# A change to a kernel

A Trainium2 kernel in raw Bass. Each change is traced through the code before it is run; then its result is given, and at the end why.

## The inputs

From the reference program:

~~~python
kernel_name = 'mk_hybrid_d1_jaxref_r8_850f54'
~~~

The reference program's inputs, by name, type and shape:

~~~text
L0_attn_a_x: float32 [2, 1024, 128]
L0_attn_a_norm_w: float32 [128]
L0_attn_a_in_w: float32 [512, 128]
L0_attn_a_in_b: float32 [512]
L0_attn_a_dwa_k: float32 [256, 1, 4]
L0_attn_a_dwa_b: float32 [256]
L0_attn_a_A: float32 [256, 16]
L0_attn_a_Bm: float32 [16, 256]
L0_attn_a_sym_k: float32 [256, 1, 9]
L0_attn_a_sym_b: float32 [256]
L0_attn_a_pw_w: float32 [256, 256]
L0_attn_a_pw_b: float32 [256]
L0_attn_a_ha_w: float32 [128, 256]
L0_attn_a_ha_b: float32 [128]
L0_attn_a_hb_w: float32 [128, 256]
L0_attn_a_hb_b: float32 [128]
L0_attn_a_fuse_w: float32 [256, 256]
L0_attn_a_fuse_b: float32 [256]
L0_attn_a_out_w: float32 [128, 256]
L0_attn_a_out_b: float32 [128]
L0_attn_b_qkv_w: float32 [384, 128]
L0_attn_b_qkv_b: float32 [384]
L0_attn_b_out_w: float32 [128, 128]
L0_attn_b_out_b: float32 [128]
L0_ffn_fast_b: float32 [16, 16]
L0_ffn_w_fc: float32 [512, 128]
L0_ffn_w_proj: float32 [128, 512]
L0_ffn_u: float32 [512, 16]
L0_ffn_v: float32 [16, 128]
L0_ffn_gate: float32 []
~~~

## The kernel

This version passes the check below. Parts that the changes do not touch are left out, as marked.

~~~python
import itertools
from contextlib import ExitStack
import concourse.bass as bass
from concourse import mybir
F32 = mybir.dt.float32
F32R = mybir.dt.float32r
ALU = mybir.AluOpType
ACT = mybir.ActivationFunctionType
AX = mybir.AxisListType
P = 128
B, L, D = 2, 1024, 128
NT = B * L // P
BT = L // P
CH = 512
NCH = B * L // CH
TC = CH // P
DI = 2 * D
KC = DI // P
DS = 16
DC = 4
KS = 9
PAD = 4
LP = L + 2 * PAD
HID = 512
KH = HID // P
RANK = 16
H, HD = 16, 8
QH = 4
GQ = H // QH
NQ = B * GQ
PARTS = 2
RJ = 2
HALF = 64
SHIFT_ROW = HALF - PARTS
NBUF = 3
NV = 2
VW = 32
VPAD = 16
VB = VPAD + VW
EPS_LN, EPS_RMS = 1e-5, 1e-6
SCALE = float(HD) ** -0.5
# ... lines 42 to 45 left out
O_BANK = 2
MBANKS = ((4, 5), (6, 7))
HT = QH * TC
# ... lines 49 to 73 left out
    return exps, turned_max, units, turned_o
E_EXP, E_TURN_MAX, M_UNIT, M_TURN_O = plan()
PROJECT_AT = (2, 3)
# ... lines 77 to 92 stand in the diff
    return EBANKS[slot % len(EBANKS)]
def m_banks(slot):
    return MBANKS[slot % 2]
def build(nc, ins, out):
# ... lines 97 to 99 left out
    with ctx:
        def sb(name, shape, dt=F32):
            return ctx.enter_context(nc.sbuf_tensor(name, shape, dt))
        def sem(name):
            return ctx.enter_context(nc.semaphore(name))
# ... lines 105 to 109 left out
        bm_n = sb("bm_n", [DS, DI])
        pw_n = sb("pw_n", [P, KC, DI])
        a_n = sb("a_n", [P, KC, DS])
        kdwa = sb("kdwa", [P, KC, DC])
        ksym = sb("ksym", [P, KC, KS])
# ... lines 115 to 118 left out
        u_n = sb("u_n", [P, KH, RANK])
        v_n = sb("v_n", [RANK, D])
        fb_n = sb("fb_n", [RANK, RANK])
        gate_n = sb("gate_n", [RANK, 1])
        vec_n = sb("vec_n", [NVEC, P])
# ... lines 124 to 126 left out
        ident = sb("ident", [P, P])
        vcol = sb("vcol", [P, NVEC])
        in_T = sb("in_T", [P, 4, D])
        hh_T = sb("hh_T", [P, 4, P])
        fu_T = sb("fu_T", [P, 2, DI])
        ob_T = sb("ob_T", [P, ROW_B + NVEC])
        vec_p = sb("vec_p", [NVEC, P])
        att_T = sb("att_T", [P, 4, P])
        u_T = sb("u_T", [RANK, HID])
        wp_T = sb("wp_T", [P, KH, D])
        fc_T = sb("fc_T", [P, HID])
# ... lines 138 to 144 stand in the diff
        v2 = sb("v2", [P, KC])
        v3 = sb("v3", [P, 1])
        w1 = sb("w1", [P, 1])
        cb = sb("cb", [P, KC])
        tern_fc = sb("tern_fc", [P, KH, D])
        tern_lo = sb("tern_lo", [P, HID])
        tern_pr = sb("tern_pr", [P, HID])
# ... lines 152 to 154 left out
        xr = sb("xr", [P, NT, D])
        h = sb("h", [P, NT, D])
        hT = sb("hT", [P, B * L])
        gate = sb("gate", [P, B, KC, L])
        val = sb("val", [P, B, KC, LP])
        acc = sb("acc", [P, B, KC, L])
        us = sb("us", [P, B, LP])
        st = sb("st", [P, 4, NT, 6])
        mv = sb("mv", [P, 4, NT, 2])
        small = sb("small", [P, 4, 8, NT])
        xr_c = sb("xr_c", [P, NT])
# ... lines 166 to 177 left out
        o_rc = sb("o_rc", [P, TC, QH, 2])
        attn = sb("attn", [P, NQ, HD, QH * BT])
        relu = gate_f[:, 0:NR * CH].rearrange("p (i c) -> p i c", i=NR)
# ... lines 181 to 188 stand in the diff
        ps = [ctx.enter_context(nc.psum_tensor(f"ps{i}", [P, 2 * CH], F32)) for i in range(4)]
        def bank(i):
# ... lines 191 to 198 stand in the diff
        s_w_in, s_w_taps, s_w_mix, s_vec = sem("s_w_in"), sem("s_w_taps"), sem("s_w_mix"), sem("s_vec")
        s_w_tern, s_w_ffn, s_w_att = sem("s_w_tern"), sem("s_w_ffn"), sem("s_w_att")
        ident_zero, ident_ready, pads_ready = sem("ident_zero"), sem("ident_ready"), sem("pads_ready")
# ... lines 202 to 215 stand in the diff
        qk_in = [sem(f"qk_in{r}") for r in range(NBUF)]
        shift_in, v4_ready = sem("shift_in"), sem("v4_ready")
        e_mm, e_read, pv_mm = sem("e_mm"), sem("e_read"), sem("pv_mm")
# ... lines 219 to 223 left out
        out_dst = out.rearrange("b (i p) d -> p (b i) d", p=P)
        vectors = [(at, v.rearrange("(m p) -> m p", p=P)) for at, v in (
# ... lines 226 to 240 stand in the diff
                sp.dma_start(dst, src).then_inc(s_w_taps, 16)
            sp.dma_start(wfc_n[:, :, :], wfc_d.rearrange("(m p) d -> p m d", p=P)).then_inc(s_w_tern, 16)
            sp.dma_start(wpr_n[:, :], wproj_d).then_inc(s_w_tern, 16)
            for dst, src in ((pw_n[:, :, :], pw_w.rearrange("(k p) c -> p k c", p=P)), (hb_n[:, :], hb_w),
                             (ha_n[:, :], ha_w), (fu_n[:, :, :], fuse_w.rearrange("(k p) c -> p k c", p=P)),
                             (ow_n[:, :], out_w), (bm_n[:, :], Bm_d)):
                sp.dma_start(dst, src).then_inc(s_w_mix, 16)
            sp.dma_start(u_n[:, :, :], u_d.rearrange("(m p) r -> p m r", p=P)).then_inc(s_w_ffn, 16)
# ... lines 249 to 261 stand in the diff
                    sp.wait_ge(wide_read, WIDE_QK + 2 * c + w + 1)
                    for i in range(PARTS):
                        sp.dma_start(scr[i, :, :, :].rearrange("x j t -> (x j) t"),
# ... lines 265 to 321 left out
        def _(pool):
# ... lines 323 to 326 left out
            for w in range(3):
                src = qkv_w.rearrange("(h w d) e -> w h d e", w=3, d=HD)[w]
# ... lines 329 to 331 left out
            pool.dma_start(ob_bc[:, :], out_b.rearrange("(a d) -> a d", a=1).broadcast_to([P, D])).then_inc(s_w_att, 16)
            src = qkv_b.rearrange("(a h w d) -> w a h d", a=1, w=3, d=HD)[2].broadcast_to([P, H, HD])
            pool.dma_start(bv_bc[:, :].rearrange("p (h d) -> p h d", d=HD), src).then_inc(s_w_att, 16)
# ... lines 335 to 344 stand in the diff
            for i in range(NT):
                pool.tensor_scalar(xr[:, i, :], x[:, i, :], xr_c[:, i:i + 1], small[:, 0, 6, i:i + 1],
                                   ALU.mult, ALU.add).then_inc(xr_step, 1)
            pool.wait_ge(s_w_att, 16 * 7)
# ... lines 349 to 360 stand in the diff
            pool.wait_ge(v4_zero, NV)
            for r in range(NBUF):
# ... lines 363 to 390 left out
                if n + 1 < NQ:
                    split_shift(2 * n + 2)
# ... lines 393 to 400 stand in the diff
                c = i % NCH
                act.wait_ge(turn_mm, i + 1)
                act.activation(hT[:, c * CH:(c + 1) * CH], bank(i % 2), ACT.Copy).then_inc(turned, 1)
            def ev(k, dst, src, func=ACT.Copy, **kw):
                act.wait_ge(setup_mm, k)
# ... lines 406 to 416 stand in the diff
                for at, (q, m) in enumerate(IN_ORDER):
                    i = WIDE_IN + b * len(IN_ORDER) + at
                    act.wait_ge(wide_mm, i + 1)
                    src, bias = bank(2 + i % 4), vcol[:, IN_B + m:IN_B + m + 1]
                    if m < KC:
                        act.activation(gate[:, b, m, q * CH:(q + 1) * CH], src, ACT.Sigmoid,
                                       bias=bias).then_inc(wide_read, 1)
# ... lines 424 to 454 stand in the diff
            for w in range(2):
                act.wait_ge(setup_mm, 6)
# ... lines 457 to 493 stand in the diff
            def first_parts(c):
                for w in range(2):
# ... lines 496 to 501 left out
            def rectify(c, wide0, sq0):
                for m in range(KH):
# ... lines 504 to 506 left out
                        act.wait_ge(sq_ready, sq0 + n - NR + 1)
                    act.activation(relu[:, n % NR, :], bank(2 + i % 4), ACT.Relu).then_inc(wide_read, 1)
# ... lines 509 to 516 stand in the diff
            rectify(1, WIDE_F1, 0)
            turn_copy(TURN_F1 + 3)
            stds(2, 0)
# ... lines 520 to 576 left out
        def _(dve):
            steps = [0]
            def settled(ins):
                steps[0] += 1
                ins.then_inc(dve_step, 1)
                dve.wait_ge(dve_step, steps[0])
# ... lines 583 to 597 left out
            def norm(f, c):
                lo, hi = TC * c, TC * (c + 1)
                dve.wait_ge(std_ready, VAR0[f] + c + 1)
                settled(dve.reciprocal(small[:, f, 2, lo:hi], small[:, f, 1, lo:hi]))
                settled(dve.scalar_tensor_tensor(out=small[:, f, 3, lo:hi], in0=mv[:, f, lo:hi, 0], scalar=-1.0,
                                                 in1=small[:, f, 2, lo:hi], op0=ALU.mult, op1=ALU.mult))
                for i in range(lo, hi):
                    ins = dve.tensor_scalar(h[:, i, :], x[:, i, :], small[:, f, 2, i:i + 1],
# ... lines 606 to 644 stand in the diff
                              apply_absolute_value=True).then_inc(dve_step, 1)
            steps[0] += 1
# ... lines 647 to 662 left out
            dve.wait_ge(dve_step, steps[0])
            dve.tensor_tensor(tern_fc[:, :, :].rearrange("p m d -> p (m d)"),
# ... lines 665 to 713 stand in the diff
                    dve.wait_ge(wide_read, i + 1)
                    if c >= 2 and m == 0:
# ... lines 716 to 721 left out
            def qkv_out(c):
# ... lines 723 to 730 left out
                dve.tensor_tensor(v_tok[:, tiles, :], bank(6 + TOK_V[c] % 2).rearrange("p (i d) -> p i d", d=D),
                                  bv_bc[:, :].unsqueeze(1).broadcast_to([P, TC, D]), ALU.add).then_inc(tok_read, 1)
# ... lines 733 to 747 stand in the diff
            for c in range(NCH):
                if c + 1 < NCH:
# ... lines 750 to 811 left out
                    squares(c + 1, WIDE_F2, TOK_F2)
                take_tokens(TOK_F2, c)
# ... lines 814 to 825 stand in the diff
                for t in range(TC):
                    mm = pe.transpose(bank(i % 2)[:, t * P:(t + 1) * P], src(t), ident[:, :])
                mm.then_inc(turn_mm, 1)
            def turn_h(f, i):
                c = i % NCH
                pe.wait_ge(xn_ready, f * NCH + c + 1)
                turn(i, lambda t: h[:, TC * c + t, :])
            def wide(i, pairs):
                if i >= 4:
                    pe.wait_ge(wide_read, i - 3)
                for k, (w, a) in enumerate(pairs):
                    mm = pe.matmul(bank(2 + i % 4), w, a, start=(k == 0), stop=(k == len(pairs) - 1))
                mm.then_inc(wide_mm, 1)
            def tokens(i, pairs):
                if i >= 2:
                    pe.wait_ge(tok_read, i - 1)
                for t in range(TC):
                    group = pairs(t)
                    for k, (a, w) in enumerate(group):
# ... lines 845 to 865 stand in the diff
                    turn_h(0, TURN_MIX + 2 * b + q)
                for at, (q, m) in enumerate(IN_ORDER):
# ... lines 868 to 876 stand in the diff
                    at = (2 * i + k) * P
                    mm = pe.transpose(bank(2)[:, at:at + P], src[:, k * P:(k + 1) * P], ident[:, :])
            mm.then_inc(setup_mm, 1)
            for a in range(2):
                for o in range(KC):
                    at = a * DI + o * P
                    mm = pe.transpose(bank(3)[:, at:at + P], fu_n[:, o, a * P:(a + 1) * P], ident[:, :])
            mm.then_inc(setup_mm, 1)
            for k in range(KC):
                pe.transpose(bank(4)[:, k * P:(k + 1) * P], ow_n[:, k * P:(k + 1) * P], ident[:, :])
                at = 2 * P + k * DS
                pe.transpose(bank(4)[:, at:at + DS], bm_n[:, k * P:(k + 1) * P], ident[0:DS, 0:DS])
            pe.wait_ge(vec_turned, 1)
            pe.transpose(bank(4)[:, ROW_B:ROW_B + NVEC], vec_p[:, :], ident[0:NVEC, 0:NVEC]).then_inc(setup_mm, 1)
            pe.wait_ge(s_w_att, 16 * 7)
# ... lines 892 to 968 stand in the diff
                    wide(wide0 + KH * c + m, [(fc_T[:, m * P:(m + 1) * P], hT[:, c * CH:(c + 1) * CH])])
            def proj(c, sq0, tok):
# ... lines 971 to 973 left out
            def qk(c):
                pe.wait_ge(turned, TURN_QKV + c + 1)
                for w in range(2):
# ... lines 977 to 983 stand in the diff
            turn_h(1, TURN_F1 + 3)
            fc(2, TURN_F1, WIDE_F1)
# ... lines 986 to 1128 left out
~~~

## The check

Each version is built for the chip and then run in the instruction-level simulator with its race detector on. The run must end, and the outputs must be finite and agree with the reference within bounds. A version can fail by a data race, a semaphore race, a deadlock, NaN or inf, wrong values, a read of memory that it has not written, or a refusal by the build. The simulator fills memory that was never written with NaN and refuses most reads of bytes that still belong to an earlier tile. The race detector takes semaphore waits and drains, with what follows from them, as order. Queue order serves between TensorE's matmuls and transposes, except in the row-tile case below; on another engine it does not order a compute instruction's write after an earlier compute instruction's read, whatever the distance. It also counts as data races, when nothing orders them, two engines on one PSUM bank and 32-partition quadrant, reads included; two matmuls from different row tiles of one tiling mode into one bank and quadrant; and two Pool instructions in which different Q7 cores both read or both write the same 16 partitions, the cores being counted from each operand's start partition. A wait on an engine's compute instruction covers its earlier compute instructions. Most reads of SBUF or PSUM bytes last written under another tensor's name are refused, padding included.

## Change 1, to the kernel above

~~~diff
--- before.py
+++ after.py
@@ -77,16 +77,20 @@
 SHIFT = 16 * PARTS * 2
 LOADS = 16 * 3 * PARTS * 2
 STORED = 16 * 2 * PARTS
-IN_B, SYM_B, DWA_B, PW_B, HA_B, HB_B, FU_B, NORM, BQ, BK = 0, 4, 6, 8, 10, 11, 12, 14, 15, 16
-NVEC = 17
+IN_B, SYM_B, DWA_B, PW_B, HA_B, HB_B, FU_B, NORM, BQ, BK, SYM_X = 0, 4, 6, 8, 10, 11, 12, 14, 15, 16, 17
+QD = P // 4
+NVEC = SYM_X + 4
 ROW_B = 2 * P + KC * DS
 TURN_MIX, TURN_F1, TURN_QKV, TURN_F2 = (NCH * i for i in range(4))
 TOK_MIX, TOK_F1, TOK_V, TOK_AO, TOK_F2 = [0, 1, 2, 3], [4, 5, 7, 9], [6, 8, 10, 11], [12, 13, 14, 15], [16, 17, 18, 19]
-VAR0 = (0, 1, 1 + NCH, 1 + 2 * NCH)
+VAR0 = (0, 2, 2 + NCH, 2 + 2 * NCH)
 WIDE_IN = 0
 IN_ORDER = [(0, 2), (0, 3), (1, 2), (1, 3), (0, 0), (0, 1), (1, 0), (1, 1)]
 WIDE_Y = WIDE_IN + 4 * NCH
 WIDE_F1 = WIDE_Y + KC * NCH
+WBX_READY, CB_READY, WP_READY = 16, 19, 21
+Y_BANKS = (2, 3, 4, 5, 6, 0, 1, 7)
+CONV_BANKS = (0, 1, 6, 7)
 WIDE_QK = WIDE_F1 + KH * NCH
 WIDE_F2 = WIDE_QK + 2 * NCH
 def e_bank(slot):
@@ -138,7 +142,9 @@
         z_s = sb("z_s", [RANK, HID])
         xy = sb("xy", [P, DI + DS])
         y1rep = sb("y1rep", [P, P])
-        wb_T = sb("wb_T", [P, KC, DI])
+        wb_T = sb("wb_T", [P, DI])
+        norm_col = sb("norm_col", [P, 1])
+        eye_q = sb("eye_q", [P, QD])
         g_T = sb("g_T", [P, DI])
         ua = sb("ua", [P, KC, P])
         v1 = sb("v1", [DS, 1])
@@ -181,8 +187,12 @@
         attn_f = attn[:, :, :, :].rearrange("p n d w -> p (n d w)")
         qk_s = [attn_f[:, 0:2 * PARTS * CH], gate_f[:, NR * CH:(NR + 2 * PARTS) * CH]]
         qk_s = [b.rearrange("p (w i c) -> p w i c", w=2, i=PARTS) for b in qk_s]
-        u_rows = h[:, :, :].rearrange("p i d -> p (i d)").rearrange("p (b l) -> p b l", b=B)
-        tap_bufs = [attn_f[:, i * CH:(i + 1) * CH] for i in range(4)]
+        wbx_T = attn_f[:, 0:4 * DI].rearrange("p (r o) -> p r o", r=4)
+        xy_x = attn_f[:, 4 * DI:4 * DI + 4 * P].rearrange("p (r c i) -> p r c i", r=4, c=NCH)
+        at = 4 * DI + 4 * P
+        diag = attn_f[:, at:at + KS * QD].rearrange("p (j i) -> p j i", j=KS)
+        u_q = us[:, :, :].rearrange("p b l -> p (b l)")[:, 0:CH]
+        mixed_q = [acc[:, r // 2, 1, r % 2 * CH:(r % 2 + 1) * CH] for r in range(4)]
         mx = sb("mx", [P, 2, HT])
         nm = sb("nm", [HT, P])
         nm_s = sb("nm_s", [HT, PARTS, P])
@@ -191,8 +201,6 @@
             return ps[i // 2][:, i % 2 * CH:(i % 2 + 1) * CH]
         def pair(i):
             return ps[i // 2][:, :]
-        def tap_buf(j):
-            return tap_bufs[(j - 1) % 4]
         q_scr = nc.dram_tensor("q_scr", [PARTS, B, 2, 2 * GQ * HD, RJ, CH], F32, kind="Internal").ap()
         k_scr = nc.dram_tensor("k_scr", [PARTS, B, 2 * GQ * HD, RJ, 2, CH], F32, kind="Internal").ap()
         s_x = [sem(f"s_x{c}") for c in range(NCH)]
@@ -202,14 +210,14 @@
         vec_turned, consts_ready, v4_zero, v4_ones = sem("vec_turned"), sem("consts_ready"), sem("v4_zero"), sem("v4_ones")
         dve_step, rc_ready, xr_step = sem("dve_step"), sem("rc_ready"), sem("xr_step")
         setup_mm, setup_ev, tern_ready, ua_ready = sem("setup_mm"), sem("setup_ev"), sem("tern_ready"), sem("ua_ready")
-        us_in = [sem(f"us_in{b}") for b in range(B)]
+        s_norm, diag_ready = sem("s_norm"), sem("diag_ready")
         var_ready, std_ready, xn_ready = sem("var_ready"), sem("std_ready"), sem("xn_ready")
         xr_coef, xr_ready = sem("xr_coef"), sem("xr_ready")
         turn_mm, turned = sem("turn_mm"), sem("turned")
         wide_mm, wide_read = sem("wide_mm"), sem("wide_read")
         tok_mm, tok_read = sem("tok_mm"), sem("tok_read")
         u_mm, u_read, conv_done, silu_done = sem("u_mm"), sem("u_read"), sem("conv_done"), sem("silu_done")
-        tap_ready, tap_added = sem("tap_ready"), sem("tap_added")
+        taps_mm, taps_silu = sem("taps_mm"), sem("taps_silu")
         sq_ready = sem("sq_ready")
         part0_ready = sem("part0_ready")
         scr_done = [sem(f"scr_done{i}") for i in range(2)]
@@ -226,15 +234,12 @@
             (IN_B, in_b), (SYM_B, sym_b), (DWA_B, dwa_b), (PW_B, pw_b), (HA_B, ha_b), (HB_B, hb_b), (FU_B, fuse_b),
             (NORM, norm_w))]
         q_k_biases = [(at, qkv_b.rearrange("(a h w d) -> w a h d", a=1, w=3, d=HD)[w]) for at, w in ((BQ, 0), (BK, 1))]
+        sym_x = sym_b.rearrange("(k r i) -> k r i", k=KC, r=4)[KC - 1].unsqueeze(1).broadcast_to([4, NCH, QD])
         block = ctx.enter_context(nc.Block())
         @block.sync
         def _(sp):
             for c in range(NCH):
                 sp.dma_start(x[:, TC * c:TC * c + TC, :], x_src[:, TC * c:TC * c + TC, :]).then_inc(s_x[c], 16)
-            for at, v in vectors[5:]:
-                sp.dma_start(vec_n[at:at + v.shape[0], :], v).then_inc(s_vec, 16)
-            for at, v in q_k_biases:
-                sp.dma_start(vec_n[at:at + 1, :].rearrange("a (h d) -> a h d", d=HD), v).then_inc(s_vec, 16)
             for dst, src in ((ksym[:, :, :], sym_k.rearrange("(k p) o t -> p k (o t)", p=P)),
                              (a_n[:, :, :], A_d.rearrange("(k p) s -> p k s", p=P)),
                              (kdwa[:, :, :], dwa_k.rearrange("(k p) o t -> p k (o t)", p=P))):
@@ -249,13 +254,6 @@
             sp.dma_start(v_n[:, :], v_d).then_inc(s_w_ffn, 16)
             sp.dma_start(fb_n[:, :], fb_d).then_inc(s_w_ffn, 16)
             sp.dma_start(gate_n[:, :], gate_d.broadcast_to([RANK, 1])).then_inc(s_w_ffn, 16)
-            sp.wait_ge(pads_ready, 5)
-            for b in range(B):
-                sp.wait_ge(u_read, 2 * (b + 1))
-                for t in range(DC):
-                    at = PAD + 1 - t
-                    sp.dma_start(us[32 * t:32 * t + 32, b, at:at + L],
-                                 u_rows[32 * t:32 * t + 32, b, :]).then_inc(us_in[b], 16)
             def store_parts(c):
                 b, half = divmod(c, 2)
                 for w, scr in ((0, q_scr[:, b, half, :, :, :]), (1, k_scr[:, b, :, :, half, :])):
@@ -335,10 +333,9 @@
             edges = val[:, :, :, :].rearrange("p b k l -> p (b k) l")
             pool.memset(edges[:, :, 0:PAD], 0.0).then_inc(pads_ready, 1)
             pool.memset(edges[:, :, PAD + L:LP], 0.0).then_inc(pads_ready, 1)
-            pool.memset(us[:, :, :], 0.0).then_inc(pads_ready, 1)
             pool.memset(ua[:, :, :], 0.0).then_inc(pads_ready, 1)
             pool.memset(y1rep[:, :], 0.0).then_inc(pads_ready, 1)
-            pool.wait_ge(s_vec, 16 * 10)
+            pool.wait_ge(s_vec, 16 * 11)
             pool.tensor_copy(vec_p[:, :].rearrange("n (a x j) -> n a j x", a=2, j=RJ),
                              vec_n[:, :].rearrange("n (a j x) -> n a j x", a=2, j=RJ)).then_inc(vec_turned, 1)
             pool.wait_ge(xr_coef, 2)
@@ -349,12 +346,6 @@
             for i in range(NT):
                 pool.wait_ge(xr_step, i + 1)
                 pool.tensor_tensor(xr[:, i, :], xr[:, i, :], ob_bc[:, :], ALU.add).then_inc(xr_ready, 1)
-            for j in range(1, KS):
-                pool.wait_ge(tap_ready, j + 1)
-                if j > 1:
-                    pool.wait_ge(tap_added, j - 1)
-                dst = acc[:, B - 1, KC - 1, CH:L]
-                pool.tensor_tensor(dst, dst, tap_buf(j), ALU.add).then_inc(tap_added, 1)
             pool.wait_ge(tok_read, TOK_MIX[-1] + 1)
             for r in range(NV):
                 pool.memset(v4[r][:, :, :, :], 0.0).then_inc(v4_zero, 1)
@@ -393,8 +384,12 @@
         @block.scalar
         def _(act):
             act.dma_start(in_n[:, :, :], in_w.rearrange("(m p) d -> p m d", p=P)).then_inc(s_w_in, 16)
-            for at, v in vectors[:5]:
+            act.dma_start(norm_col[:, :], norm_w.rearrange("(p a) -> p a", a=1)).then_inc(s_norm, 16)
+            for at, v in vectors:
                 act.dma_start(vec_n[at:at + v.shape[0], :], v).then_inc(s_vec, 16)
+            for at, v in q_k_biases:
+                act.dma_start(vec_n[at:at + 1, :].rearrange("a (h d) -> a h d", d=HD), v).then_inc(s_vec, 16)
+            act.dma_start(vec_n[SYM_X:SYM_X + 4, :].rearrange("r (c i) -> r c i", c=NCH), sym_x).then_inc(s_vec, 16)
             def root(f, lo, hi, k=0):
                 act.activation(small[:, f, k + 1, lo:hi], small[:, f, k, lo:hi], ACT.Sqrt).then_inc(std_ready, 1)
             def turn_copy(i):
@@ -406,11 +401,16 @@
                 act.activation(dst, src, func, **kw).then_inc(setup_ev, 1)
             def flat(w):
                 return w[:, :, :].rearrange("p m o -> p (m o)")
-            act.wait_ge(var_ready, 1)
-            act.activation(small[:, 0, 2:4, :], small[:, 0, 0:2, :], ACT.Sqrt).then_inc(std_ready, 1)
-            ev(1, vcol[:, :], bank(0)[:, 0:NVEC])
-            act.wait_ge(setup_ev, 1)
-            ev(2, flat(in_T), bank(1), ACT.Identity, scale=vcol[:, NORM:NORM + 1])
+            def first_std(b):
+                act.wait_ge(var_ready, b + 1)
+                tiles = slice(BT * b, BT * (b + 1))
+                act.activation(small[:, 0, 2:4, tiles], small[:, 0, 0:2, tiles], ACT.Sqrt).then_inc(std_ready, 1)
+            act.wait_ge(s_norm, 16)
+            ev(1, flat(in_T), bank(1), ACT.Identity, scale=norm_col[:, 0:1])
+            first_std(0)
+            ev(2, vcol[:, :], bank(0)[:, 0:NVEC])
+            first_std(1)
+            act.wait_ge(setup_ev, 2)
             for b in range(B):
                 for q in range(2):
                     turn_copy(TURN_MIX + 2 * b + q)
@@ -424,31 +424,9 @@
                     else:
                         act.activation(val[:, b, m - KC, PAD + q * CH:PAD + (q + 1) * CH], src, ACT.Identity,
                                        bias=bias).then_inc(wide_read, 1)
-            def causal_out(b):
-                for q in range(2):
-                    act.wait_ge(u_mm, 2 * b + q + 1)
-                    act.activation(u_rows[:, b, q * CH:(q + 1) * CH], bank(6 + q), ACT.Copy).then_inc(u_read, 1)
-            def tap(j):
-                k, src = KC - 1, val[:, B - 1, KC - 1, j + CH:j + L]
-                if j == 0:
-                    act.activation(acc[:, B - 1, k, CH:L], src, ACT.Identity, scale=ksym[:, k, 0:1],
-                                   bias=vcol[:, SYM_B + k:SYM_B + k + 1]).then_inc(tap_ready, 1)
-                else:
-                    if j > 4:
-                        act.wait_ge(tap_added, j - 4)
-                    act.activation(tap_buf(j), src, ACT.Identity, scale=ksym[:, k, j:j + 1]).then_inc(tap_ready, 1)
             def silu(b):
-                for k in range(KC):
-                    if (b, k) == (B - 1, KC - 1):
-                        act.wait_ge(tap_added, KS - 1)
-                        act.wait_ge(conv_done, 2 * KC * B - 1)
-                    else:
-                        act.wait_ge(conv_done, 2 * (KC * b + k + 1))
-                    act.activation(acc[:, b, k, :], acc[:, b, k, :], ACT.Silu).then_inc(silu_done, 1)
-            act.wait_ge(pads_ready, 5)
-            act.wait_ge(s_w_taps, 16 * 3)
-            act.wait_ge(wide_read, WIDE_IN + 8 * B)
-            causal_out(0)
+                act.wait_ge(conv_done, 2 * (b + 1))
+                act.activation(acc[:, b, 0, :], acc[:, b, 0, :], ACT.Silu).then_inc(silu_done, 1)
             ev(3, flat(hh_T), bank(2))
             ev(4, flat(fu_T), bank(3))
             ev(5, ob_T[:, :], bank(4)[:, 0:ROW_B + NVEC])
@@ -457,37 +435,40 @@
                 act.activation(att_T[:, w, :].rearrange("p (a x j) -> p a j x", a=2, j=RJ),
                                bank(5)[:, w * P:(w + 1) * P].rearrange("p (a j x) -> p a j x", a=2, j=RJ), ACT.Copy)
             ev(6, flat(att_T)[:, 2 * P:4 * P], bank(5)[:, 2 * P:4 * P])
-            tap(0)
-            tap(1)
-            causal_out(1)
-            tap(2)
-            ev(7, u_T[:, :], bank(6)[0:RANK, :])
-            ev(8, flat(wp_T), bank(7))
+            for r in range(4):
+                act.wait_ge(taps_mm, 1)
+                act.activation(mixed_q[r], bank(CONV_BANKS[r]), ACT.Silu,
+                               bias=vcol[:, SYM_X + r:SYM_X + r + 1]).then_inc(taps_silu, 1)
             silu(0)
-            tap(3)
-            ev(9, xy[:, :], bank(0)[:, 0:DI + DS])
-            ev(10, z_s[:, :], bank(1)[0:RANK, :], ACT.Identity, scale=gate_n[:, 0:1])
-            ev(11, v1[:, :], bank(4)[0:DS, 0:1])
-            act.wait_ge(setup_ev, 9)
+            ev(7, xy[:, :], bank(3)[:, 0:DI + DS])
+            act.wait_ge(setup_ev, 7)
+            act.activation(xy_x, xy[:, P:DI].rearrange("p (r i) -> p r i", r=4).unsqueeze(2).broadcast_to(
+                [P, 4, NCH, QD]), ACT.Copy)
             for t in range(DC):
                 ins = act.activation(y1rep[:, 32 * t:32 * t + DS], xy[:, DI:DI + DS], ACT.Copy)
             ins.then_inc(setup_ev, 1)
-            ev(12, flat(wb_T), bank(2))
-            ev(13, g_T[:, :], bank(3)[:, 0:DI])
-            tap(4)
-            tap(5)
-            tap(6)
-            ev(14, fc_T[:, :], bank(6))
-            ev(15, v2[:, :], bank(0)[:, 0:KC])
-            tap(7)
-            ev(16, w1[:, :], bank(1)[:, 0:1], ACT.Identity, bias=vcol[:, HB_B:HB_B + 1])
-            ev(17, v3[:, :], bank(7)[:, 0:1], ACT.Identity, bias=vcol[:, HA_B:HA_B + 1])
-            tap(8)
+            ev(8, v1[:, :], bank(4)[0:DS, 0:1])
+            ev(9, w1[:, :], bank(4)[:, 1:2], ACT.Identity, bias=vcol[:, HB_B:HB_B + 1])
+            ev(10, u_T[:, :], bank(5)[0:RANK, :])
+            act.wait_ge(u_mm, 1)
+            act.activation(u_q, bank(2), ACT.Copy).then_inc(u_read, 1)
+            ev(11, z_s[:, :], bank(4)[0:RANK, :], ACT.Identity, scale=gate_n[:, 0:1])
+            ev(12, v2[:, :], bank(5)[:, 0:KC])
+            act.wait_ge(setup_mm, 13)
+            act.activation(wb_T[:, :], bank(6)[:, 0:DI], ACT.Copy)
+            act.activation(g_T[:, :], bank(6)[:, DI:2 * DI], ACT.Copy).then_inc(setup_ev, 1)
+            for i in range(2):
+                act.wait_ge(setup_mm, 14)
+                act.activation(wbx_T[:, 2 * i:2 * i + 2, :].rearrange("p r o -> p (r o)"), bank(i),
+                               ACT.Copy).then_inc(setup_ev, 1)
+            silu(1)
+            ev(15, v3[:, :], bank(7)[:, 0:1], ACT.Identity, bias=vcol[:, HA_B:HA_B + 1])
             for o in range(KC):
-                act.wait_ge(setup_mm, 18)
-                act.activation(cb[:, o:o + 1], bank(0)[:, o:o + 1], ACT.Identity,
+                act.wait_ge(setup_mm, 16)
+                act.activation(cb[:, o:o + 1], bank(7)[:, 4 + o:5 + o], ACT.Identity,
                                bias=vcol[:, FU_B + o:FU_B + o + 1]).then_inc(setup_ev, 1)
-            silu(1)
+            ev(17, flat(wp_T), bank(2))
+            ev(18, fc_T[:, :], bank(3))
             def stds(f, c):
                 act.wait_ge(var_ready, VAR0[f] + c + 1)
                 root(f, TC * c, TC * (c + 1))
@@ -509,8 +490,8 @@
             stds(1, 0)
             stds(1, 1)
             turn_copy(TURN_F1)
+            stds(1, 2)
             turn_copy(TURN_F1 + 1)
-            stds(1, 2)
             rectify(0, WIDE_F1, 0)
             turn_copy(TURN_F1 + 2)
             stds(1, 3)
@@ -606,39 +587,97 @@
                                             small[:, f, 3, i:i + 1], ALU.mult, ALU.add)
                     if i == hi - 1:
                         ins.then_inc(xn_ready, 1)
-            for c in range(NCH):
+            def x_stats(c):
                 dve.wait_ge(s_x[c], 16)
                 for i in range(TC * c, TC * (c + 1)):
                     dve.bn_stats(st[:, 0, i, :], x[:, i, :]).then_inc(dve_step, 1)
-            steps[0] += NT
-            for i in range(NT):
-                dve.wait_ge(dve_step, steps[0] - NT + i + 1)
-                dve.bn_aggr(mv[:, 0, i, :], st[:, 0, i, :]).then_inc(dve_step, 1)
-            steps[0] += NT
-            dve.wait_ge(dve_step, steps[0])
-            settled(dve.tensor_scalar(small[:, 0, 0, :], mv[:, 0, :, 1], EPS_LN, None, ALU.add))
-            dve.scalar_tensor_tensor(out=small[:, 0, 1, :], in0=small[:, 0, 0, :], scalar=EPS_RMS,
-                                     in1=mv[:, 0, :, 1], op0=ALU.mult, op1=ALU.add).then_inc(var_ready, 1)
-            dve.wait_ge(std_ready, 1)
-            settled(dve.reciprocal(small[:, 0, 4:6, :], small[:, 0, 2:4, :]))
-            settled(dve.scalar_tensor_tensor(out=small[:, 0, 7, :], in0=mv[:, 0, :, 0], scalar=-1.0,
-                                             in1=small[:, 0, 5, :], op0=ALU.mult, op1=ALU.mult))
-            for c in range(NCH):
+                steps[0] += TC
+            def x_vars(b):
+                lo, hi = BT * b, BT * (b + 1)
+                dve.wait_ge(dve_step, steps[0])
+                for i in range(lo, hi):
+                    dve.bn_aggr(mv[:, 0, i, :], st[:, 0, i, :]).then_inc(dve_step, 1)
+                steps[0] += BT
+                dve.wait_ge(dve_step, steps[0])
+                settled(dve.tensor_scalar(small[:, 0, 0, lo:hi], mv[:, 0, lo:hi, 1], EPS_LN, None, ALU.add))
+                dve.scalar_tensor_tensor(out=small[:, 0, 1, lo:hi], in0=small[:, 0, 0, lo:hi], scalar=EPS_RMS,
+                                         in1=mv[:, 0, lo:hi, 1], op0=ALU.mult, op1=ALU.add).then_inc(var_ready, 1)
+            def x_coefs(b):
+                lo, hi = BT * b, BT * (b + 1)
+                dve.wait_ge(std_ready, b + 1)
+                settled(dve.reciprocal(small[:, 0, 4:6, lo:hi], small[:, 0, 2:4, lo:hi]))
+                settled(dve.scalar_tensor_tensor(out=small[:, 0, 7, lo:hi], in0=mv[:, 0, lo:hi, 0], scalar=-1.0,
+                                                 in1=small[:, 0, 5, lo:hi], op0=ALU.mult, op1=ALU.mult))
+            def x_norm(c):
                 for i in range(TC * c, TC * (c + 1)):
                     ins = dve.tensor_scalar(h[:, i, :], x[:, i, :], small[:, 0, 5, i:i + 1],
                                             small[:, 0, 7, i:i + 1], ALU.mult, ALU.add)
                 ins.then_inc(xn_ready, 1)
-                if c == 1:
-                    dve.tensor_scalar(xr_c[:, :], small[:, 0, 4, :], 1.0, None, ALU.add).then_inc(xr_coef, 1)
-                    dve.scalar_tensor_tensor(out=small[:, 0, 6, :], in0=mv[:, 0, :, 0], scalar=-1.0,
-                                             in1=small[:, 0, 4, :], op0=ALU.mult, op1=ALU.mult).then_inc(xr_coef, 1)
+            x_stats(0)
+            x_stats(1)
+            x_vars(0)
+            x_stats(2)
+            x_coefs(0)
+            x_norm(0)
+            x_norm(1)
+            x_stats(3)
+            x_vars(1)
+            dve.wait_ge(ident_ready, 1)
+            settled(dve.tensor_reduce(eye_q[:, :], ident[:, :].rearrange("p (r i) -> p i r", r=4), AX.X, ALU.add))
             dve.wait_ge(s_w_taps, 16 * 3)
-            dve.wait_ge(pads_ready, 5)
+            dve.tensor_tensor(diag, eye_q[:, :].unsqueeze(1).broadcast_to([P, KS, QD]),
+                              ksym[:, KC - 1, :].unsqueeze(2).broadcast_to([P, KS, QD]),
+                              ALU.mult).then_inc(diag_ready, 1)
+            x_coefs(1)
+            x_norm(2)
+            x_norm(3)
+            dve.tensor_scalar(xr_c[:, :], small[:, 0, 4, :], 1.0, None, ALU.add).then_inc(xr_coef, 1)
+            dve.scalar_tensor_tensor(out=small[:, 0, 6, :], in0=mv[:, 0, :, 0], scalar=-1.0,
+                                     in1=small[:, 0, 4, :], op0=ALU.mult, op1=ALU.mult).then_inc(xr_coef, 1)
+            dve.wait_ge(s_w_taps, 16 * 3)
+            dve.wait_ge(pads_ready, 4)
             for k in range(KC):
                 for t in range(DC):
                     ins = dve.tensor_scalar(ua[:, k, 32 * t:32 * t + DS], a_n[:, k, :], kdwa[:, k, t:t + 1], None,
                                             ALU.mult)
             ins.then_inc(ua_ready, 1)
+            def conv(b, streams):
+                tap = {}
+                for j in range(KS):
+                    for k, lo, w in streams:
+                        src, dst = val[:, b, k, j + lo:j + lo + w], acc[:, b, k, lo:lo + w]
+                        if j == 0:
+                            ins = dve.tensor_scalar(dst, src, ksym[:, k, 0:1], vcol[:, SYM_B + k:SYM_B + k + 1],
+                                                    ALU.mult, ALU.add)
+                        else:
+                            dve.wait_ge(dve_step, tap[k, lo])
+                            ins = dve.scalar_tensor_tensor(out=dst, in0=src, scalar=ksym[:, k, j:j + 1], in1=dst,
+                                                           op0=ALU.mult, op1=ALU.add)
+                        if j < KS - 1:
+                            steps[0] += 1
+                            tap[k, lo] = steps[0]
+                            ins.then_inc(dve_step, 1)
+                        else:
+                            ins.then_inc(conv_done, 1)
+            def gated(m):
+                for c in range(NCH):
+                    b, q = divmod(c, 2)
+                    dve.wait_ge(wide_mm, WIDE_Y + NCH * m + c + 1)
+                    dve.scalar_tensor_tensor(out=gate[:, b, m, q * CH:(q + 1) * CH], in0=bank(Y_BANKS[NCH * m + c]),
+                                             scalar=cb[:, m:m + 1], in1=gate[:, b, m, q * CH:(q + 1) * CH],
+                                             op0=ALU.add, op1=ALU.mult).then_inc(wide_read, 1)
+            def mixed(c):
+                dve.wait_ge(tok_mm, TOK_MIX[c] + 1)
+                dve.wait_ge(xr_ready, TC * (c + 1))
+                add_tokens(TOK_MIX, c, xr)
+            def add_tokens(tok, c, base):
+                tiles = slice(TC * c, TC * (c + 1))
+                dve.tensor_tensor(x[:, tiles, :].rearrange("p i d -> p (i d)"), bank(6 + tok[c] % 2),
+                                  base[:, tiles, :].rearrange("p i d -> p (i d)"), ALU.add).then_inc(tok_read, 1)
+            dve.wait_ge(setup_ev, 2)
+            for b in range(B):
+                dve.wait_ge(wide_read, WIDE_IN + 8 * b + 4)
+                conv(b, [(0, 0, CH), (0, CH, CH)])
             dve.wait_ge(s_w_tern, 16 * 2)
             wfc = wfc_n[:, :, :]
             dve.tensor_reduce(sc[:, 0, 0:KH], wfc, AX.X, ALU.add,
@@ -665,49 +704,9 @@
                               tern_fc[:, :, :].rearrange("p m d -> p (m d)"), tern_lo[:, :],
                               ALU.subtract).then_inc(tern_ready, 1)
             dve.tensor_tensor(tern_pr[:, :], tern_pr[:, :], tern_pl[:, :], ALU.subtract).then_inc(tern_ready, 1)
-            def conv(b, streams):
-                tap = {}
-                for j in range(KS):
-                    for k, lo, w in streams:
-                        src, dst = val[:, b, k, j + lo:j + lo + w], acc[:, b, k, lo:lo + w]
-                        if j == 0:
-                            ins = dve.tensor_scalar(dst, src, ksym[:, k, 0:1], vcol[:, SYM_B + k:SYM_B + k + 1],
-                                                    ALU.mult, ALU.add)
-                        else:
-                            dve.wait_ge(dve_step, tap[k, lo])
-                            ins = dve.scalar_tensor_tensor(out=dst, in0=src, scalar=ksym[:, k, j:j + 1], in1=dst,
-                                                           op0=ALU.mult, op1=ALU.add)
-                        if j < KS - 1:
-                            steps[0] += 1
-                            tap[k, lo] = steps[0]
-                            ins.then_inc(dve_step, 1)
-                        else:
-                            ins.then_inc(conv_done, 2 * w // L)
-            def gated(b):
-                for q in range(2):
-                    for m in range(KC):
-                        i = WIDE_Y + (2 * b + q) * KC + m
-                        dve.wait_ge(wide_mm, i + 1)
-                        dve.scalar_tensor_tensor(out=gate[:, b, m, q * CH:(q + 1) * CH], in0=bank(2 + i % 4),
-                                                 scalar=cb[:, m:m + 1], in1=gate[:, b, m, q * CH:(q + 1) * CH],
-                                                 op0=ALU.add, op1=ALU.mult).then_inc(wide_read, 1)
-            def mixed(c):
-                dve.wait_ge(tok_mm, TOK_MIX[c] + 1)
-                dve.wait_ge(xr_ready, TC * (c + 1))
-                add_tokens(TOK_MIX, c, xr)
-            def add_tokens(tok, c, base):
-                tiles = slice(TC * c, TC * (c + 1))
-                dve.tensor_tensor(x[:, tiles, :].rearrange("p i d -> p (i d)"), bank(6 + tok[c] % 2),
-                                  base[:, tiles, :].rearrange("p i d -> p (i d)"), ALU.add).then_inc(tok_read, 1)
-            dve.wait_ge(setup_ev, 1)
-            dve.wait_ge(wide_read, WIDE_IN + 4)
-            conv(0, [(k, 0, L) for k in range(KC)])
-            dve.wait_ge(wide_read, WIDE_IN + 8 + 4)
-            conv(1, [(0, 0, CH), (0, CH, CH), (1, 0, CH)])
-            dve.wait_ge(setup_ev, 20)
+            dve.wait_ge(setup_ev, CB_READY)
             gated(0)
-            mixed(0)
-            mixed(1)
+            gated(1)
             def squares(c, wide0, tok):
                 for m in range(KH):
                     i = wide0 + KH * c + m
@@ -733,15 +732,16 @@
             def mix_stats(c):
                 dve.wait_ge(tok_read, TOK_MIX[c] + 1)
                 chunk_stats(1, c)
+            mixed(0)
             mix_stats(0)
+            mixed(1)
+            norm(1, 0)
             mix_stats(1)
-            norm(1, 0)
+            mixed(2)
             norm(1, 1)
-            gated(1)
-            mixed(2)
             mix_stats(2)
+            mixed(3)
             norm(1, 2)
-            mixed(3)
             mix_stats(3)
             squares(0, WIDE_F1, TOK_F1)
             norm(1, 3)
@@ -814,12 +814,12 @@
         @block.tensor
         def _(pe):
             pe.wait_ge(ident_ready, 1)
-            pe.wait_ge(s_vec, 16 * 10)
-            pe.transpose(bank(0)[:, 0:NVEC], vec_n[:, :], ident[0:NVEC, 0:NVEC]).then_inc(setup_mm, 1)
             pe.wait_ge(s_w_in, 16)
             for m in range(4):
                 mm = pe.transpose(bank(1)[:, m * P:(m + 1) * P], in_n[:, m, :], ident[:, :])
             mm.then_inc(setup_mm, 1)
+            pe.wait_ge(s_vec, 16 * 11)
+            pe.transpose(bank(0)[:, 0:NVEC], vec_n[:, :], ident[0:NVEC, 0:NVEC]).then_inc(setup_mm, 1)
             def turn(i, src):
                 if i >= 2:
                     pe.wait_ge(turned, i - 1)
@@ -845,21 +845,48 @@
                         mm = pe.matmul(bank(6 + i % 2)[:, t * P:(t + 1) * P], a, w,
                                        start=(k == 0), stop=(k == len(group) - 1))
                 mm.then_inc(tok_mm, 1)
-            def causal(b):
-                for q in range(2):
-                    if b:
-                        pe.wait_ge(u_read, 2 * (b - 1) + q + 1)
-                    for k in range(KC):
-                        mm = pe.matmul(bank(6 + q), ua[:, k, :], val[:, b, k, PAD + q * CH:PAD + (q + 1) * CH],
-                                       start=(k == 0), stop=(k == KC - 1))
+            def sym_taps():
+                for j in range(KS):
+                    for r in range(4):
+                        rows = slice(QD * r, QD * (r + 1))
+                        for c in range(NCH):
+                            b, q = divmod(c, 2)
+                            mm = pe.matmul(bank(CONV_BANKS[r])[QD * c:QD * (c + 1), :], diag[rows, j, :],
+                                           val[rows, b, KC - 1, q * CH + j:q * CH + j + CH],
+                                           start=(j == 0), stop=(j == KS - 1), tile_position=(QD * r, QD * c))
+                mm.then_inc(taps_mm, 1)
+            def causal(k):
+                for t in range(DC):
+                    for c in range(NCH):
+                        b, q = divmod(c, 2)
+                        at = PAD - 1 + t + q * CH
+                        mm = pe.matmul(bank(2)[QD * c:QD * (c + 1), :], ua[:, k, QD * t:QD * (t + 1)],
+                                       val[:, b, k, at:at + CH], start=(k == 0 and t == 0),
+                                       stop=(k == KC - 1 and t == DC - 1), tile_position=(0, QD * c))
+                if k == KC - 1:
                     mm.then_inc(u_mm, 1)
-            def y_mm(b, q, blocks=range(KC)):
-                pe.wait_ge(us_in[b], 16 * DC)
-                for m in blocks:
-                    cols = slice(q * CH, (q + 1) * CH)
-                    wide(WIDE_Y + (2 * b + q) * KC + m,
-                         [(wb_T[:, k, m * P:(m + 1) * P], acc[:, b, k, cols]) for k in range(KC)]
-                         + [(g_T[:, m * P:(m + 1) * P], us[:, b, PAD + q * CH:PAD + (q + 1) * CH])])
+            def y_mm(m):
+                cols = slice(m * P, (m + 1) * P)
+                for c in range(NCH):
+                    b, q = divmod(c, 2)
+                    pe.wait_ge(silu_done, b + 1)
+                    if (m, c) == (1, NCH - 1):
+                        pe.wait_ge(setup_ev, CB_READY)
+                    pe.matmul(bank(Y_BANKS[NCH * m + c]), wb_T[:, cols], acc[:, b, 0, q * CH:(q + 1) * CH],
+                              start=True, stop=False)
+                pe.wait_ge(u_read, 1)
+                for c in range(NCH):
+                    rows = slice(QD * c, QD * (c + 1))
+                    pe.matmul(bank(Y_BANKS[NCH * m + c]), g_T[rows, cols], u_q[rows, :], start=False, stop=False,
+                              tile_position=(QD * c, 0))
+                pe.wait_ge(setup_ev, WBX_READY)
+                for r in range(4):
+                    for c in range(NCH):
+                        rows = slice(QD * c, QD * (c + 1))
+                        mm = pe.matmul(bank(Y_BANKS[NCH * m + c]), wbx_T[rows, r, cols], mixed_q[r][rows, :],
+                                       start=False, stop=(r == 3), tile_position=(QD * c, 0))
+                        if r == 3:
+                            mm.then_inc(wide_mm, 1)
             pe.wait_ge(setup_ev, 2)
             for b in range(B):
                 for q in range(2):
@@ -868,9 +895,12 @@
                     c = 2 * b + q
                     pe.wait_ge(turned, TURN_MIX + c + 1)
                     wide(WIDE_IN + b * len(IN_ORDER) + at, [(in_T[:, m, :], hT[:, c * CH:(c + 1) * CH])])
-            pe.wait_ge(ua_ready, 1)
+            pe.wait_ge(turned, TURN_MIX + NCH)
+            pe.wait_ge(wide_read, WIDE_IN + 8 + 4)
+            pe.wait_ge(diag_ready, 1)
+            pe.wait_ge(pads_ready, 4)
+            sym_taps()
             pe.wait_ge(wide_read, WIDE_IN + 8 * B)
-            causal(0)
             pe.wait_ge(s_w_mix, 16 * 6)
             for i, src in enumerate((hb_n, ha_n)):
                 for k in range(KC):
@@ -892,77 +922,73 @@
             for w in range(3):
                 pe.transpose(bank(5)[:, w * P:(w + 1) * P], qkv_n[:, w, :], ident[:, :])
             pe.transpose(bank(5)[:, 3 * P:4 * P], ao_n[:, :], ident[:, :]).then_inc(setup_mm, 1)
-            causal(1)
-            pe.wait_ge(u_read, 2 * B)
-            pe.wait_ge(s_w_ffn, 16 * 4)
-            for m in range(KH):
-                mm = pe.transpose(bank(6)[0:RANK, m * P:(m + 1) * P], u_n[:, m, :], ident[:, :])
-            mm.then_inc(setup_mm, 1)
-            pe.wait_ge(tern_ready, 2)
-            for m in range(KH):
-                mm = pe.transpose(bank(7)[:, m * P:(m + 1) * P], tern_pr[:, m * P:(m + 1) * P], ident[:, :])
-            mm.then_inc(setup_mm, 1)
+            pe.wait_ge(ua_ready, 1)
+            pe.wait_ge(setup_ev, 3)
+            causal(0)
             pe.wait_ge(setup_ev, 5)
             for k in range(KC):
-                pe.matmul(bank(0)[:, 0:DI], hh_T[:, k, :], pw_n[:, k, :], start=(k == 0), stop=(k == KC - 1))
+                pe.matmul(bank(3)[:, 0:DI], hh_T[:, k, :], pw_n[:, k, :], start=(k == 0), stop=(k == KC - 1))
             for k in range(KC):
-                mm = pe.matmul(bank(0)[:, DI:DI + DS], hh_T[:, KC + k, :], ob_T[:, DI + k * DS:DI + (k + 1) * DS],
+                mm = pe.matmul(bank(3)[:, DI:DI + DS], hh_T[:, KC + k, :], ob_T[:, DI + k * DS:DI + (k + 1) * DS],
                                start=(k == 0), stop=(k == KC - 1))
             mm.then_inc(setup_mm, 1)
-            pe.wait_ge(setup_ev, 7)
-            pe.matmul(bank(1)[0:RANK, :], fb_n[:, :], u_T[:, :], start=True, stop=True).then_inc(setup_mm, 1)
             for k in range(KC):
                 mm = pe.matmul(bank(4)[0:DS, 0:1], a_n[:, k, :], vcol[:, DWA_B + k:DWA_B + k + 1],
                                start=(k == 0), stop=(k == KC - 1))
             mm.then_inc(setup_mm, 1)
-            pe.wait_ge(setup_ev, 9)
             for k in range(KC):
-                mm = pe.matmul(bank(2)[:, k * DI:(k + 1) * DI], xy[:, k * P:(k + 1) * P], fu_T[:, 1, :],
-                               start=True, stop=True)
-            mm.then_inc(setup_mm, 1)
-            pe.wait_ge(setup_ev, 12)
-            pe.matmul(bank(3)[:, 0:DI], y1rep[:, :], fu_T[:, 0, :], start=True, stop=True).then_inc(setup_mm, 1)
-            pe.wait_ge(setup_ev, 14)
-            pe.wait_ge(silu_done, KC)
-            y_mm(0, 0, [0])
-            pe.matmul(bank(6), v_n[:, :], z_s[:, :], start=True, stop=False)
+                mm = pe.matmul(bank(4)[:, 1:2], hh_T[:, k, :], vcol[:, PW_B + k:PW_B + k + 1],
+                               start=(k == 0), stop=(k == KC - 1))
+            mm.then_inc(setup_mm, 1)
+            pe.wait_ge(setup_ev, 6)
+            pe.wait_ge(s_w_ffn, 16 * 4)
             for m in range(KH):
-                mm = pe.matmul(bank(6)[:, m * P:(m + 1) * P], tern_fc[:, m, :], ident[:, :], start=False,
-                               stop=(m == KH - 1))
-            mm.then_inc(setup_mm, 1)
-            y_mm(0, 0, [1])
+                mm = pe.transpose(bank(5)[0:RANK, m * P:(m + 1) * P], u_n[:, m, :], ident[:, :])
+            mm.then_inc(setup_mm, 1)
+            causal(1)
+            pe.wait_ge(setup_ev, 11)
+            pe.matmul(bank(4)[0:RANK, :], fb_n[:, :], u_T[:, :], start=True, stop=True).then_inc(setup_mm, 1)
             for k in range(KC):
-                mm = pe.matmul(bank(0)[:, k:k + 1], bm_n[:, k * P:(k + 1) * P], v1[:, :], start=True, stop=True)
-            mm.then_inc(setup_mm, 1)
-            for k in range(KC):
-                mm = pe.matmul(bank(1)[:, 0:1], hh_T[:, k, :], vcol[:, PW_B + k:PW_B + k + 1],
-                               start=(k == 0), stop=(k == KC - 1))
-            mm.then_inc(setup_mm, 1)
-            y_mm(0, 1, [0])
-            pe.wait_ge(setup_ev, 16)
+                mm = pe.matmul(bank(5)[:, k:k + 1], bm_n[:, k * P:(k + 1) * P], v1[:, :], start=True, stop=True)
+            mm.then_inc(setup_mm, 1)
+            pe.wait_ge(taps_silu, 4)
+            pe.matmul(bank(6)[:, 0:DI], xy[:, 0:P], fu_T[:, 1, :], start=True, stop=True)
+            pe.matmul(bank(6)[:, DI:2 * DI], y1rep[:, :], fu_T[:, 0, :], start=True, stop=True).then_inc(setup_mm, 1)
+            for r in range(4):
+                mm = pe.matmul(bank(r // 2)[:, r % 2 * DI:(r % 2 + 1) * DI], xy_x[:, r, :, :].rearrange("p c i -> p (c i)"),
+                               fu_T[:, 1, :], start=True, stop=True)
+            mm.then_inc(setup_mm, 1)
+            pe.wait_ge(setup_ev, 13)
             for k in range(KC):
                 mm = pe.matmul(bank(7)[:, 0:1], hh_T[:, KC + k, :], v2[:, k:k + 1],
                                start=(k == 0), stop=(k == KC - 1))
             mm.then_inc(setup_mm, 1)
-            y_mm(0, 1, [1])
-            pe.wait_ge(setup_ev, 18)
+            pe.wait_ge(setup_ev, 14)
+            y_mm(0)
+            pe.wait_ge(setup_ev, 17)
             for o in range(KC):
-                pe.matmul(bank(0)[:, o:o + 1], fu_T[:, 0, o * P:(o + 1) * P], v3[:, :], start=True, stop=False)
-                mm = pe.matmul(bank(0)[:, o:o + 1], fu_T[:, 1, o * P:(o + 1) * P], w1[:, :], start=False, stop=True)
-            mm.then_inc(setup_mm, 1)
-            pe.wait_ge(setup_ev, 20)
-            for b in range(B):
-                if b:
-                    pe.wait_ge(silu_done, KC * (b + 1))
-                    for q in range(2):
-                        y_mm(b, q)
-                    turn_h(1, TURN_F1)
-                    turn_h(1, TURN_F1 + 1)
-                for q in range(2):
-                    pe.wait_ge(wide_read, WIDE_Y + (2 * b + q + 1) * KC)
-                    tokens(TOK_MIX[2 * b + q],
-                           lambda t: [(gate[:, b, k, q * CH + t * P:q * CH + (t + 1) * P], ob_T[:, k * P:(k + 1) * P])
-                                      for k in range(KC)])
+                pe.matmul(bank(7)[:, 4 + o:5 + o], fu_T[:, 0, o * P:(o + 1) * P], v3[:, :], start=True, stop=False)
+                mm = pe.matmul(bank(7)[:, 4 + o:5 + o], fu_T[:, 1, o * P:(o + 1) * P], w1[:, :], start=False, stop=True)
+            mm.then_inc(setup_mm, 1)
+            y_mm(1)
+            pe.wait_ge(tern_ready, 2)
+            pe.wait_ge(wide_read, WIDE_Y + 1)
+            for m in range(KH):
+                mm = pe.transpose(bank(2)[:, m * P:(m + 1) * P], tern_pr[:, m * P:(m + 1) * P], ident[:, :])
+            mm.then_inc(setup_mm, 1)
+            pe.wait_ge(wide_read, WIDE_Y + 2)
+            pe.matmul(bank(3), v_n[:, :], z_s[:, :], start=True, stop=False)
+            for m in range(KH):
+                mm = pe.matmul(bank(3)[:, m * P:(m + 1) * P], tern_fc[:, m, :], ident[:, :], start=False,
+                               stop=(m == KH - 1))
+            mm.then_inc(setup_mm, 1)
+            for c in range(NCH):
+                b, q = divmod(c, 2)
+                pe.wait_ge(wide_read, WIDE_Y + NCH + c + 1)
+                tokens(TOK_MIX[c],
+                       lambda t: [(gate[:, b, k, q * CH + t * P:q * CH + (t + 1) * P], ob_T[:, k * P:(k + 1) * P])
+                                  for k in range(KC)])
+            turn_h(1, TURN_F1)
             def fc(c, turn0, wide0):
                 pe.wait_ge(turned, turn0 + c + 1)
                 for m in range(KH):
@@ -977,7 +1003,9 @@
                     wide(WIDE_QK + 2 * c + w, [(att_T[:, w, :], hT[:, c * CH:(c + 1) * CH])])
             def v(c):
                 tokens(TOK_V[c], lambda t: [(hT[:, c * CH + t * P:c * CH + (t + 1) * P], att_T[:, 2, :])])
+            pe.wait_ge(setup_ev, WP_READY)
             fc(0, TURN_F1, WIDE_F1)
+            turn_h(1, TURN_F1 + 1)
             turn_h(1, TURN_F1 + 2)
             fc(1, TURN_F1, WIDE_F1)
             proj(0, 0, TOK_F1)
~~~

### Trace

1. The diff in order.
   - Constants: NVEC 17 to 21, VAR0, `WBX_READY, CB_READY, WP_READY = 16, 19, 21`, Y_BANKS, CONV_BANKS.
   - SBUF: wb_T becomes [P, DI]. norm_col and eye_q are new. wbx_T, xy_x and diag are views of attn, u_q of us, and mixed_q of acc[:, :, 1].
   - Semaphores: us_in, tap_ready and tap_added go; s_norm, diag_ready, taps_mm and taps_silu come.
   - SP: vector loads move to the ACT queue, and the us shift loop goes.
   - Pool: the us memset and the tap adds go; s_vec is awaited at 16*11.
   - ACT: two first_std calls, a new ev numbering, Silu of four convolution banks, and `stds(1, 2)` earlier.
   - DVE: x statistics per batch, diag, conv for k = 0 only, ternary work after conv, `gated` by m.
   - PE: sym_taps, causal by tap, tiled y_mm, new bank use for the setup products, and later token and turn order.

2. Counts. s_vec: 8 vectors, 2 biases and sym_x make 11, as awaited. pads_ready: two edges, ua and y1rep make 4. setup_ev: in_T 1, vcol 2, hh 3, fu 4, ob 5, att 6, xy 7, y1rep 8, v1 9, w1 10, u_T 11, z_s 12, v2 13, wb/g 14, wbx 15 and 16, v3 17, cb 18 and 19, wp 20, fc 21. The constants 16, 19 and 21 agree. On PE, setup_mm runs in_T 1, vcol 2, hh 3, fu 4, ob 5, att 6, xy 7, v1 8, w1 9, u_T 10, z_s 11, v2 12, wb/g 13, wbx 14, v3 15, cb 16, wp 17, fc 18, matching each `ev(k, ...)`.

3. Views. attn holds 8*8*32 = 2048 elements; diag ends at 1024 + 512 + 288 = 1824, so it fits. eye_q[p, i] sums ident over r, giving 1 where p % 32 = i. diag is then a 32-row diagonal per row group.

4. sym_taps. Row tile r writes only CONV_BANKS[r], at quadrant c. Do two row tiles meet in one bank and quadrant? r = 0, 1, 2, 3 go to banks 0, 1, 6, 7, so no. Each quadrant sees `start` once, at j = 0, which the Trainium skill's PSUM page makes sound per quadrant. Before it, `pe.wait_ge(turned, TURN_MIX + NCH)` frees banks 0 and 1. The bias row SYM_X + r repeats channels 128 + 32r + i over c, matching the output rows.

5. causal. Did the offset change? Formerly us held u shifted by `PAD + 1 - t` and was read from PAD, giving position l - 1 + t. Now `at = PAD - 1 + t + q * CH` reads val at PAD + l - 1 + t, which is the same. The last index reached is 3 + 3 + 512 + 511 = 1029, below 1032. Rows 16 to 31 of each quadrant are zeros from ua. Bank 2 is free after `pe.wait_ge(setup_ev, 3)`. ACT's write of y1rep follows Pool's memset through taps_mm, because PE waited for `pads_ready, 4` before the taps. This closes.

6. Setup products in bank 4. Which engine touches it between setup_mm 8 and 9? PE runs:
   - `mm = pe.matmul(bank(4)[0:DS, 0:1], a_n[:, k, :], ...)`, then the increment to 8;
   - `mm = pe.matmul(bank(4)[:, 1:2], hh_T[:, k, :], ...)`, then the increment to 9.

   The old `pe.wait_ge(setup_ev, 9)` between them is deleted, and the next wait, `pe.wait_ge(setup_ev, 6)`, comes after both. ACT runs `ev(8, v1[:, :], bank(4)[0:DS, 0:1])`, whose body waits only for `setup_mm` >= 8.

   ACT may therefore read bank 4, quadrant 0, while PE writes column 1 of all four quadrants. Does any earlier ACT wait imply 9? ev 7 asks for 7, `act.wait_ge(setup_ev, 7)` is ACT's own count, `silu(0)` asks for conv_done, and taps_mm precedes all of this on PE. None does.

   In the other direction, PE's wait for setup_ev 6 does not cover v1, which is the ninth increment. The columns are disjoint, but the skill's PSUM page says different columns of one bank and quadrant still collide. The pair is unordered: a data race.

7. Remaining setup banks. z_s in bank 4 waits for setup_ev 11, which covers w1 and u_T. v2 in bank 5 follows the same wait. Banks 0, 1 and 6 wait for `taps_silu, 4`. wb/g share one increment, 13, and each wbx read waits for 14, after both banks are written. In bank 7, v3 is read by 17 before the cb products start. These close.

8. y_mm. For bank Y_BANKS[4m + c], the full-array wb_T product comes first, then only row tile c. One bank never sees two row tiles of one mode within a group. For m = 1, c = 3, bank 7 waits for CB_READY. g_T rows 32c + s carry y1 copies, and wbx_T rows (c, i) carry channel 128 + 32r + i, so the algebra holds.

9. Tokens after y_mm. The loop waits `wide_read, WIDE_Y + NCH + c + 1`. For c = 0 this is 16 + 4 + 1 = 21, and bank 6 was the first m = 1 bank read, so it is free. For c = 1 it is 22, and `tokens(1, ...)` writes bank 6 + 1 = 7 with no tok_read wait because i < 2. But Y_BANKS[7] = 7 is read by `gated(1)` at its fourth trip, which makes wide_read 24.

   Could another wait raise the bound to 24? Earlier PE waits ask for at most WIDE_Y + 2 = 18. So the token matmul can overwrite y of chunk 3 before DVE reads it: a second unordered pair, and possibly lost values too. The c = 3 trip waits for 24, but comes too late for this write.

10. Deadlock search. DVE's conv precedes its wait for CB_READY, and silu(1) needs only conv_done 4. PE's tern_ready wait needs DVE work placed before `gated(0)`. `stds(1, 2)` before `turn_copy(TURN_F1 + 1)` needs mixed(2), whose tokens PE issues before any turn of F1; norm(1, 1) needs stds(1, 1), already issued. No cycle appears. Banks 2 and 3 wait for wide_read 17 and 18 before the wp and fc products, and fc waits for WP_READY.

11. Weighing. Two PSUM pairs lack order on every schedule: the v1 read against the w1 products in bank 4, met first, and the token write of bank 7 against DVE's read of y. The first cannot change values in a sequential simulator, but the detector counts two engines on one bank and quadrant. The forecast is a data race, starting at bank 4.

Verdict before the run: it fails with a data race (chance of passing: 4 in 100).

### Result

The version failed with a data race.

~~~text
PsumBankConflict: PSUM bank conflict (core 0): Activation READ(ps2) and the earlier PE WRITE(ps2) both use PSUM bank 4, partitions 0-31, and nothing orders them: the earlier instruction is PE instruction #222 and engine Activation is only synchronized with PE instructions through #220.
Prior Instruction I-3432 :  PE Matmult out=[dt.float32@ps2_set+1:[[1024, 128], [1, 1]]] in=[dt.float32@vcol_set+9:[[21, 128], [1, 1]], dt.float32@hh_T_set+128:[[512, 128], [1, 128]]] start_tensor_calc=False stop_tensor_calc=True tile_size=(128, 128) tile_position=(0, 0)  update:S[setup_mm]++1
Current Instruction I-531 : ACT Activation wait:S[setup_mm]>=8 out=[dt.float32@v1_set:[[1, 16], [1, 1]]] in=[dt.float32@ps2_set:[[1024, 16], [1, 1]], 0, 1, 0] func=ActivationFunctionType.Copy  update:S[setup_ev]++1
~~~

## Trying a fix

Step 6 found it: `v1` is read from bank 4, partitions 0-31, at `setup_mm` >= 8, while PE #222, the `vcol_set+9` product that makes 9, is unordered (ACT knows #220). The read must await 9. Step 9's bank 7 write needs `wide_read` 24 too.

~~~diff
--- before.py
+++ after.py
@@ -448,5 +448,5 @@
                 ins = act.activation(y1rep[:, 32 * t:32 * t + DS], xy[:, DI:DI + DS], ACT.Copy)
             ins.then_inc(setup_ev, 1)
-            ev(8, v1[:, :], bank(4)[0:DS, 0:1])
+            ev(9, v1[:, :], bank(4)[0:DS, 0:1])
             ev(9, w1[:, :], bank(4)[:, 1:2], ACT.Identity, bias=vcol[:, HB_B:HB_B + 1])
             ev(10, u_T[:, :], bank(5)[0:RANK, :])
@@ -985,5 +985,5 @@
             for c in range(NCH):
                 b, q = divmod(c, 2)
-                pe.wait_ge(wide_read, WIDE_Y + NCH + c + 1)
+                pe.wait_ge(wide_read, WIDE_Y + NCH + (NCH if c else 1))
                 tokens(TOK_MIX[c],
                        lambda t: [(gate[:, b, k, q * CH + t * P:q * CH + (t + 1) * P], ob_T[:, k * P:(k + 1) * P])
~~~

Waiting for 9 puts both bank 4 products before the `v1` read; PE reaches 9 without `v1`, and its next bank 4 write waits for `setup_ev` 11. For c = 1 the token write now waits for `wide_read` 24, which `gated(1)` supplies before `mixed(0)`, so no cycle arises. All increments stay as they were. The remaining risk is a fault in left-out lines or numerics that the first stop hid. Chance of passing: 85 in 100.

The patched version passed the check.

The pass confirms that awaiting `setup_mm` 9 orders the `v1` read; the patched version was not run on a chip. The first hunk gives up only the overlap of that read with the w1 products; the second holds back the token products of c = 1 until `gated(1)` has read bank 7. A PE wait for `v1`'s increment between the two products would also serve. The bank 7 hunk was not tested alone: its need rests on step 9's count.

## Why change 1 failed

The rule comes from the check's statement and the Trainium skill's PSUM page: disjoint columns of one bank and quadrant do not keep a TensorE write and a reader apart. Before the change w1 was written to `bank(1)` and v1 to `bank(4)`, so the two never met. On the chip, by that page, a matmul racing a reader raises `PSUM_COLLISION` and the reader mostly gets wrong data, so a run there would be harmed when the two overlap (not run).

For bank 7 the rule is that a count must cover the last read of the bank that is reused. Formerly the y products used only banks 2 to 5, apart from the tokens' banks 6 and 7.

The trace in hindsight. The forecast was right, and step 6 decided it. The wait that step 6 notes as deleted, `pe.wait_ge(setup_ev, 9)`, was not the protector: in the old numbering 9 was xy, and v1 was 11.

Step 9's second fault recounts correctly: for c = 1 the wait is 16 + 4 + 1 + 1 = 22, while the fourth `gated(1)` read, the one of bank 7, makes 24. The failing run stopped before it, so no run showed it. The patched version no longer has it: `(NCH if c else 1)` makes the wait 24 for c = 1 to 3. Step 10 is borne out by the patched version's pass, which shows no deadlock.

To carry over. When a change packs two small matmul results into one PSUM bank, check that the reader of the first either waits for the later matmul into that bank and quadrant or is awaited by TensorE before that matmul, because disjoint columns do not separate a reader from TensorE.
